# Layer-normed selective scan block gated by a top-2 expert mixture

A Trainium2 kernel in raw Bass, and a series of changes to it. Each change is traced through the code, then its result is given.

The kernel takes 2048 tokens in four chunks of 512 (`NCH`) and walks the inner dimension in eight tiles of 128 (`NT`), two tiles per trip of `in_pairs`. The Tensor engine does the projections, the expert products and the sums over states. The Scalar engine computes decays, SiLU and softplus terms, GPSIMD computes the drives and the expert sum, and the Vector engine runs convolution, scan and gating. The sync engine streams weight records into `w_rec`, expert and output weights into the two slots of `w_ring`, and spreads `dt` and `u` over partitions into `dt_rep` and `u_rep`. Everything is ordered by hand with counting semaphores, including waits between instructions of one engine.

## The inputs

The reference program's inputs, by name, type and shape:

~~~text
L0_attn_hidden_states: float32 [2, 1024, 512]
L0_attn_W_in: float32 [2048, 512]
L0_attn_conv_w: float32 [1024, 4]
L0_attn_conv_b: float32 [1024]
L0_attn_W_x: float32 [64, 1024]
L0_attn_W_dt: float32 [1024, 32]
L0_attn_b_dt: float32 [1024]
L0_attn_A_log: float32 [1024, 16]
L0_attn_D: float32 [1024]
L0_attn_W_out: float32 [512, 1024]
L0_ffn_gate_w: float32 [512, 8]
L0_ffn_expert_w: float32 [8, 512, 512]
~~~

## The kernel

This version passes the check below.

~~~python
from contextlib import ExitStack
import concourse.bass as bass
from concourse import mybir
F32 = mybir.dt.float32
ALU = mybir.AluOpType
ACT = mybir.ActivationFunctionType
AX_X = mybir.AxisListType.X
P = 128
BATCH, SEQ, H = 2, 1024, 512
D_IN, N, K, R, E = 1024, 16, 4, 32, 8
TOK = BATCH * SEQ
TC = 512
NCH = TOK // TC
PER_ROW = SEQ // TC
NT = D_IN // P
HK = H // P
TT = TC // P
NG = 4
NQ = N // NG
CH = P // NG
NR = P // CH
UNITS = NR * NQ
SSM = R + 2 * N
ONES_ROW = 64
RMS_EPS, LN_EPS = 1e-6, 1e-5
LNEXP, SILU = "natural_log_exp_and_others", "silu_and_others"
RING = 2
REP_DMAS = 2 * NG * NR
PAIRS = NT // 2
def scan_moe(nc, x, win, wdt0, wx, wring, gate_w, a_log, conv_w, conv_b, d_skip, bc_dram, out):
    with ExitStack() as ctx:
        def sb(name, *shape):
            return ctx.enter_context(nc.sbuf_tensor(name, [P, *shape], F32))
        def ps(name, *shape):
            return ctx.enter_context(nc.psum_tensor(name, [P, *shape], F32))
        def sem(name):
            return ctx.enter_context(nc.semaphore(name))
        xnT = sb("xnT", HK, TOK)
        ring = sb("ring", 2 * RING * NQ, TC)
        decay, drive = ring[:, 0:RING * NQ, :], ring[:, RING * NQ:, :]
        w_ring = sb("w_ring", 2, HK, H)
        w_rec = sb("w_rec", 2 * HK + 1, P)
        w_dt0 = sb("w_dt0", P)
        w_x = sb("w_x", NT, SSM)
        w_gate = sb("w_gate", HK, E)
        xy = sb("xy", 2, NT, TC)
        gate = sb("gate", 2, TC)
        moe = sb("moe", TT, H)
        dt_rep = sb("dt_rep", 2, NR, TC)
        u_rep = sb("u_rep", 2, NR, TC)
        b_all, c_all = sb("b_all", NQ, TC), sb("c_all", NQ, TC)
        x_pad = sb("x_pad", TC + K - 1)
        z = sb("z", 2, TC)
        halo = sb("halo", NT, K - 1)
        t_e, t_l = sb("t_e", TC), sb("t_l", TC)
        dt, u = sb("dt", TC), sb("u", TC)
        dt_in = sb("dt_in", TC)
        part = sb("part", 2, H)
        y_t = sb("y_t", TC)
        res = sb("res", H)
        state = sb("state", NT * UNITS)
        a_neg = sb("a_neg", NT * UNITS)
        cw, cb, dsk = sb("cw", NT * K), sb("cb", NT), sb("dsk", NT)
        ident = sb("ident", P)
        stack = sb("stack", CH)
        w_e = sb("w_e", 16, E)
        spare = [dt_rep[:, 1, r, :] for r in range(NR)]
        ident_i, stats, mv = spare[0][:, 0:P], spare[1][:, 0:96], spare[1][:, 96:128]
        stats, mv = stats.rearrange("p (k f) -> p k f", f=6), mv.rearrange("p (k f) -> p k f", f=2)
        nv, nl, nr, nt_, m1 = (spare[1][:, 128 + 16 * k:144 + 16 * k] for k in range(5))
        logit, rank, cmp_ = (spare[2][:, 128 * k:128 * (k + 1)].rearrange("p (t e) -> p t e", e=E) for k in range(3))
        ssm = sb("ssm", TT, SSM)
        sq = y_t[:, 0:TT * SSM].rearrange("p (t f) -> p t f", f=SSM)
        grp = sb("grp", TT, SSM // N)
        rv, rl, rr, rt = sb("rv", TT, 3), sb("rl", TT, 3), sb("rr", TT, 3), sb("rt", TT, 3)
        y_ps, f_ps = ps("y_ps", 2, TC), ps("f_ps", 2, TC)
        x_ps, g_ps, dt_ps, o_ps = ps("x_ps", TC), ps("g_ps", TC), ps("dt_ps", TC), ps("o_ps", TC)
        s_const = sem("s_const")
        s_x = [sem(f"s_x{g}") for g in range(NCH)]
        s_rec = sem("s_rec")
        s_wr = [sem(f"s_wr{s}") for s in range(2)]
        s_bc0 = sem("s_bc0")
        s_bc = sem("s_bc")
        s_rep = [sem(f"s_rep{s}") for s in range(2)]
        s_res = sem("s_res")
        s_out = sem("s_out")
        id_zero, id_ok = sem("id_zero"), sem("id_ok")
        stack_ok = sem("stack_ok")
        a_exp, a_ok = sem("a_exp"), sem("a_ok")
        dve_link, act_link = sem("dve_link"), sem("act_link")
        ln_v, ln_r = sem("ln_v"), sem("ln_r")
        xn_ok = sem("xn_ok")
        tr_mm, tr_ev = sem("tr_mm"), sem("tr_ev")
        lg_mm = sem("lg_mm")
        lg_d, lg_e, we_ok = sem("lg_d"), sem("lg_e"), sem("we_ok")
        x_mm, x_ev = sem("x_mm"), sem("x_ev")
        conv_ok = sem("conv_ok")
        x_ok = sem("x_ok")
        g_mm, g_ev, g_ok = sem("g_mm"), sem("g_ev"), sem("g_ok")
        ssm_mm, ssm_v, ssm_r = sem("ssm_mm"), sem("ssm_v"), sem("ssm_r")
        ssm_ok, ssmT_mm, dtin_ok = sem("ssm_ok"), sem("ssmT_mm"), sem("dtin_ok")
        dt_mm, dt_ln, dt_ok = sem("dt_mm"), sem("dt_ln"), sem("dt_ok")
        decay_ok = sem("decay_ok")
        drive_ok = sem("drive_ok")
        scan_ok = sem("scan_ok")
        prod_ok = sem("prod_ok")
        sum_ok = sem("sum_ok")
        gated = sem("gated")
        f_mm = sem("f_mm")
        f_ev = sem("f_ev")
        f_add = sem("f_add")
        moe_ok = sem("moe_ok")
        moe_clear = sem("moe_clear")
        o_mm, o_mul, o_add = sem("o_mm"), sem("o_mul"), sem("o_add")
        chunk_ready = sem("chunk_ready")
        x_t = x.rearrange("(n p) h -> n p h", p=P)
        out_t = out.rearrange("(n p) h -> n p h", p=P)
        b_rows = R + N
        block = ctx.enter_context(nc.Block())
        def in_pairs(eng, chunk_body):
            with eng.Fori(0, PAIRS - 1) as pr:
                chunk_body(pr, False)
            chunk_body(PAIRS - 1, True)
        @block.sync
        def _(sp):
            for dst, src in ((a_neg[:, :], a_log), (w_x[:, :, :], wx), (w_gate[:, :, :], gate_w),
                             (cw[:, :], conv_w), (cb[:, :], conv_b), (dsk[:, :], d_skip), (w_dt0[:, :], wdt0)):
                sp.dma_start(dst, src).then_inc(s_const, 16)
            for g in range(NCH):
                for i in range(TT):
                    sp.dma_start(ring[:, g * TT + i, :], x_t[g * TT + i]).then_inc(s_x[g], 16)
            sp.dma_start(w_rec[:, :, :], win[0]).then_inc(s_rec, 16)
            sp.dma_start(w_ring[:, 0, :, :], wring[0]).then_inc(s_wr[0], 16)
            for t in range(NT):
                sp.wait_ge(x_mm, t + 1)
                sp.wait_ge(s_rec, 16 * t + 16)
                sp.dma_start(w_rec[:, :, :], win[t + 1]).then_inc(s_rec, 16)
            def value(v):
                return v if isinstance(v, int) else sp.snap(v)
            def spread(s, stepped, used):
                sp.wait_ge(dt_ok, stepped)
                if used is not None:
                    sp.wait_ge(decay_ok, used)
                    sp.wait_ge(drive_ok, used)
                for src, dst in ((dt, dt_rep), (u, u_rep)):
                    for g in range(NG):
                        for r in range(NR):
                            sp.dma_start(dst[CH * g:CH * (g + 1), s, r, :],
                                         src[CH * r:CH * (r + 1), :]).then_inc(s_rep[s], 16)
            def store(c, i):
                k = TT * c + i
                sp.wait_ge(o_add, k + 1)
                sp.dma_start(out_t[k], moe[:, i, :]).then_inc(s_out, 16)
            def load_residual(c, i):
                k = TT * c + i
                sp.wait_ge(o_add, k)
                sp.dma_start(res[:, :], x_t[k]).then_inc(s_res, 16)
            def finish(c):
                for i in range(TT):
                    load_residual(c, i)
                    if i >= 1:
                        store(c, i - 1)
                store(c, TT - 1)
                if c < NCH - 1:
                    sp.wait_ge(o_mm, TT * (c + 1))
                    sp.dma_start(w_ring[:, 0, :, :], wring[0]).then_inc(s_wr[0], 16)
            for c in range(NCH):
                sp.wait_ge(dtin_ok, c + 1)
                sp.dma_start(bc_dram[c], dt_in[R:R + 2 * N, :]).then_inc(s_bc0, 16)
                sp.wait_ge(s_bc0, 16 * (c + 1))
                if c:
                    sp.wait_ge(prod_ok, RING + NR * NT * c)
                for k, dst in ((0, b_all), (N, c_all)):
                    for g in range(NG):
                        rows = bc_dram[c, k + NQ * g:k + NQ * (g + 1), :].rearrange("(o q) t -> o q t", o=1)
                        sp.dma_start(dst[CH * g:CH * (g + 1), :, :],
                                     rows.broadcast_to([CH, NQ, TC])).then_inc(s_bc, 16)
                spread(0, NT * c + 1, UNITS * (NT * c - 1) if c else None)
                if c:
                    finish(c - 1)
                def body(pr, last, c=c):
                    for s in range(2):
                        t = pr * 2 + s
                        n = NT * c + t
                        tiles, landed = value(n + 1), value(16 * (NT + n + 1))
                        x_tiles, experts = value(NT * (c + 1) + t + 1), value(TT * n)
                        stepped, used = value(n + 2), value(UNITS * n)
                        record, expert = value(t + 1), value(t + 1)
                        sp.wait_ge(g_mm, tiles)
                        if c < NCH - 1:
                            sp.wait_ge(x_mm, x_tiles)
                        sp.wait_ge(f_mm, experts)
                        sp.wait_ge(s_rec, landed)
                        if not (last and s == 1):
                            spread(1 - s, stepped, used)
                        sp.dma_start(w_rec[:, :, :], win[record]).then_inc(s_rec, 16)
                        sp.dma_start(w_ring[:, 1 - s, :, :], wring[expert]).then_inc(s_wr[1 - s], 16)
                for pr in range(PAIRS):
                    body(pr, pr == PAIRS - 1)
                sp.wait_ge(f_mm, TT * NT * (c + 1))
                sp.dma_start(w_ring[:, 1, :, :], wring[E + 1]).then_inc(s_wr[1], 16)
            finish(NCH - 1)
            sp.wait_ge(s_out, 16 * (TOK // P))
        @block.gpsimd
        def _(pool):
            pool.memset(ident_i[:, :], 0.0).then_inc(id_zero, 1)
            pool.wait_ge(id_zero, 1)
            pool.affine_select(out=ident[:, :], in_=ident_i[:, :], compare_op=ALU.not_equal, fill=1.0, base=0,
                               pattern=[[-1, P]], channel_multiplier=1).then_inc(id_ok, 1)
            pool.memset(moe[:, :, :], 0.0).then_inc(moe_clear, 1)
            pool.sem_inc(f_add, 2)
            for c in range(NCH):
                pool.wait_ge(s_bc, 16 * 2 * NG * (c + 1))
                pool.wait_ge(moe_clear, c + 1)
                def body(pr, last, c=c):
                    for s in range(2):
                        t = pr * 2 + s
                        for r in range(NR):
                            for q in range(NQ):
                                if r == 0 and q == 0:
                                    n = NT * c + t
                                    pool.wait_ge(prod_ok, NR * n + 1)
                                    pool.wait_ge(s_rep[s], 16 * REP_DMAS * (PAIRS * c + pr + 1))
                                elif q == 0:
                                    pool.wait_ge(prod_ok, NR * (NT * c + t) + r + 1)
                                pool.tensor_tensor(drive[:, NQ * (r % RING) + q, :], u_rep[:, s, r, :],
                                                   b_all[:, q, :], ALU.mult).then_inc(drive_ok, 1)
                            k = TT * (NT * c + t) + r
                            pool.wait_ge(f_ev, k + 3)
                            if c:
                                pool.wait_ge(f_add, k + 3 - TT)
                            else:
                                pool.wait_ge(f_add, k + 2)
                            pool.tensor_tensor(moe[:, r, :], moe[:, r, :], part[:, r % 2, :],
                                               ALU.add).then_inc(f_add, 1)
                in_pairs(pool, body)
                for i in range(TT):
                    k = TT * c + i
                    pool.wait_ge(o_mul, k + 1)
                    pool.wait_ge(s_res, 16 * (k + 1))
                    pool.tensor_tensor(moe[:, i, :], moe[:, i, :], res[:, :], ALU.add).then_inc(o_add, 1)
                if c < NCH - 1:
                    pool.wait_ge(s_out, 16 * TT * (c + 1))
                    pool.memset(moe[:, :, :], 0.0).then_inc(moe_clear, 1)
        @block.scalar
        def _(act):
            links = [0]
            act.sem_inc(f_ev, 2)
            act.preload_act_table_set(LNEXP)
            act.wait_ge(s_const, 16 * 7)
            act.activation(a_neg[:, :], a_neg[:, :], ACT.Exp).then_inc(a_exp, 1)
            def rsqrt_guess(src, tmp, dst, done, link_at):
                act.activation(tmp, src, ACT.Ln).then_inc(act_link, 1)
                act.wait_ge(act_link, link_at)
                act.activation(dst, tmp, ACT.Exp, scale=-0.5).then_inc(done, 1)
            act.wait_ge(ln_v, 1)
            links[0] += 1
            rsqrt_guess(nv, nl, nr, ln_r, links[0])
            for k in range(16):
                act.wait_ge(tr_mm, k + 1)
                act.copy(xnT[:, :, P * k:P * (k + 1)],
                         f_ps[:, k % 2, :].rearrange("p (k t) -> p k t", k=HK)).then_inc(tr_ev, 1)
            act.wait_ge(lg_d, 1)
            act.activation(w_e[:, :, :], logit[:, :, :], ACT.Exp).then_inc(lg_e, 1)
            def copy_x(c, t):
                j = NT * c + t
                act.wait_ge(x_mm, j + 1)
                act.wait_ge(conv_ok, j)
                act.copy(x_pad[:, K - 1:], x_ps[:, :]).then_inc(x_ev, 1)
            def silu_x(c, t, s):
                j = NT * c + t
                act.wait_ge(conv_ok, j + 1)
                act.activation(xy[:, c % 2, t, :], z[:, s, :], ACT.Silu).then_inc(x_ok, 1)
            act.preload_act_table_set(SILU)
            with act.Fori(0, PAIRS) as pr:
                for s in range(2):
                    copy_x(0, pr * 2 + s)
                    silu_x(0, pr * 2 + s, s)
            act.preload_act_table_set(LNEXP)
            def step_sizes(n, links_at):
                act.wait_ge(dt_mm, n + 1)
                act.wait_ge(dt_ok, n)
                act.activation(t_e[:, :], dt_ps[:, :], ACT.Abs).then_inc(act_link, 1)
                act.wait_ge(act_link, links_at + 1)
                act.activation(t_e[:, :], t_e[:, :], ACT.Exp, scale=-1.0).then_inc(act_link, 1)
                act.wait_ge(act_link, links_at + 2)
                act.activation(t_l[:, :], t_e[:, :], ACT.Ln, bias=1.0).then_inc(dt_ln, 1)
            def decays(c, t, pr, s, r):
                n = NT * c + t
                if r == 0:
                    act.wait_ge(s_rep[s], 16 * REP_DMAS * (PAIRS * c + pr + 1))
                act.wait_ge(sum_ok, NR * n + r + 1)
                for q in range(NQ):
                    act.activation(decay[:, NQ * (r % RING) + q, :], dt_rep[:, s, r, :], ACT.Exp,
                                   scale=a_neg[:, bass.ds(t * UNITS + r * NQ + q, 1)]).then_inc(decay_ok, 1)
            def weigh_expert(c, t, i):
                k = TT * (NT * c + t) + i
                act.wait_ge(f_mm, k + 1)
                act.wait_ge(f_add, k + 1)
                act.activation(part[:, i % 2, :], f_ps[:, i % 2, :], ACT.Copy,
                               scale=w_e[:, TT * c + i, bass.ds(t, 1)]).then_inc(f_ev, 1)
            act.wait_ge(a_ok, 1)
            act.wait_ge(we_ok, 1)
            for c in range(NCH):
                act.wait_ge(ssm_v, c + 1)
                links[0] += 1
                rsqrt_guess(rv[:, :, :], rl[:, :, :], rr[:, :, :], ssm_r, links[0])
                if c:
                    act.wait_ge(f_add, 2 + TT * NT * c)
                    act.preload_act_table_set(SILU)
                    act.activation(moe[:, :, :], moe[:, :, :], ACT.Silu).then_inc(moe_ok, 1)
                    act.preload_act_table_set(LNEXP)
                step_sizes(NT * c, links[0])
                links[0] += 2
                start = links[0]
                def body(pr, last, c=c, start=start):
                    for s in range(2):
                        t = pr * 2 + s
                        n = NT * c + t
                        decays(c, t, pr, s, 0)
                        act.wait_ge(g_mm, n + 1)
                        if s == 0:
                            act.wait_ge(gated, n)
                        act.copy(gate[:, s, :], g_ps[:, :]).then_inc(g_ev, 1)
                        if c < NCH - 1:
                            copy_x(c + 1, t)
                        decays(c, t, pr, s, 1)
                        if not (last and s == 1):
                            step_sizes(n + 1, start + 2 * t)
                        weigh_expert(c, t, 0)
                        decays(c, t, pr, s, 2)
                        weigh_expert(c, t, 1)
                        if s == 1:
                            act.preload_act_table_set(SILU)
                            if c < NCH - 1:
                                if c >= 1:
                                    act.wait_ge(o_mm, TT * c)
                                for v in range(2):
                                    silu_x(c + 1, pr * 2 + v, v)
                            act.wait_ge(g_ev, n + 1)
                            for v in range(2):
                                act.activation(gate[:, v, :], gate[:, v, :], ACT.Silu).then_inc(g_ok, 1)
                            act.preload_act_table_set(LNEXP)
                        decays(c, t, pr, s, 3)
                        weigh_expert(c, t, 2)
                        weigh_expert(c, t, 3)
                in_pairs(act, body)
                links[0] += 2 * (NT - 1)
            act.wait_ge(f_add, 2 + TT * NT * NCH)
            act.preload_act_table_set(SILU)
            act.activation(moe[:, :, :], moe[:, :, :], ACT.Silu).then_inc(moe_ok, 1)
        @block.vector
        def _(dve):
            links = [0]
            def link(ins):
                links[0] += 1
                ins.then_inc(dve_link, 1)
                dve.wait_ge(dve_link, links[0])
            def newton(v, r, t):
                link(dve.tensor_tensor(t, v, r, ALU.mult))
                link(dve.tensor_tensor(t, t, r, ALU.mult))
                link(dve.tensor_scalar(t, t, -0.5, 1.5, ALU.mult, ALU.add))
                link(dve.tensor_tensor(r, r, t, ALU.mult))
            dve.sem_inc(prod_ok, RING)
            dve.memset(dt_in[:, :], 1.0).then_inc(dve_link, 1)
            dve.memset(halo[:, :, :], 0.0).then_inc(dve_link, 1)
            links[0] += 2
            for g in range(NCH):
                dve.wait_ge(s_x[g], 16 * TT)
                for i in range(TT):
                    link_last = dve.bn_stats(stats[:, g * TT + i, :], ring[:, g * TT + i, :])
                    link_last.then_inc(dve_link, 1)
                    links[0] += 1
            dve.wait_ge(dve_link, links[0])
            for k in range(16):
                dve.bn_aggr(mv[:, k, :], stats[:, k, :]).then_inc(dve_link, 1)
                links[0] += 1
            dve.wait_ge(dve_link, links[0])
            link(dve.tensor_scalar(nv, mv[:, :, 1], LN_EPS, None, ALU.add))
            dve.sem_inc(ln_v, 1)
            dve.wait_ge(ln_r, 1)
            newton(nv, nr, nt_)
            for k in range(16):
                dve.tensor_scalar(ring[:, k, :], ring[:, k, :], mv[:, k, 0:1], nr[:, k:k + 1],
                                  ALU.subtract, ALU.mult).then_inc(xn_ok, 1)
            dve.wait_ge(id_ok, 1)
            link(dve.tensor_reduce(stack[:, :], ident[:, :].rearrange("p (g c) -> p c g", g=NG), AX_X, ALU.add))
            dve.sem_inc(stack_ok, 1)
            dve.wait_ge(a_exp, 1)
            dve.tensor_scalar(a_neg[:, :], a_neg[:, :], -1.0, None, ALU.mult).then_inc(a_ok, 1)
            dve.wait_ge(lg_mm, 1)
            link(dve.tensor_copy(logit[:, :, :], o_ps[:, 0:16 * E].rearrange("p (t e) -> p t e", e=E)))
            link(dve.tensor_reduce(m1, logit[:, :, :], AX_X, ALU.max))
            link(dve.memset(rank[:, :, :], 0.0))
            for e in range(E):
                if e:
                    dve.tensor_tensor(cmp_[:, :, 0:e], logit[:, :, e:e + 1].broadcast_to([P, 16, e]),
                                      logit[:, :, 0:e], ALU.is_gt).then_inc(dve_link, 1)
                    links[0] += 1
                dve.tensor_tensor(cmp_[:, :, e:E], logit[:, :, e:e + 1].broadcast_to([P, 16, E - e]),
                                  logit[:, :, e:E], ALU.is_ge).then_inc(dve_link, 1)
                links[0] += 1
                dve.wait_ge(dve_link, links[0])
                link(dve.tensor_tensor(rank[:, :, :], rank[:, :, :], cmp_[:, :, :], ALU.add))
            link(dve.tensor_tensor(logit[:, :, :], logit[:, :, :],
                                   m1.rearrange("p (t o) -> p t o", o=1).broadcast_to([P, 16, E]),
                                   ALU.subtract))
            dve.sem_inc(lg_d, 1)
            link(dve.tensor_scalar(rank[:, :, :], rank[:, :, :], 2.0, None, ALU.is_le))
            dve.wait_ge(lg_e, 1)
            link(dve.tensor_tensor(w_e[:, :, :], w_e[:, :, :], rank[:, :, :], ALU.mult))
            link(dve.tensor_reduce(m1, w_e[:, :, :], AX_X, ALU.add))
            link(dve.reciprocal(m1, m1))
            dve.tensor_tensor(w_e[:, :, :], w_e[:, :, :],
                              m1.rearrange("p (t o) -> p t o", o=1).broadcast_to([P, 16, E]),
                              ALU.mult).then_inc(we_ok, 1)
            def convolve(c, t, s, at):
                j = NT * c + t
                dve.wait_ge(x_ev, j + 1)
                dve.tensor_scalar(x_pad[:, 0:K - 1], halo[:, t, :], 1.0, None, ALU.mult).then_inc(dve_link, 1)
                dve.wait_ge(dve_link, at + 1)
                dve.tensor_scalar(halo[:, t, :], x_pad[:, TC:TC + K - 1], 1.0, None, ALU.mult).then_inc(dve_link, 1)
                if s == 0:
                    dve.wait_ge(x_ok, j)
                dve.tensor_scalar(z[:, s, :], x_pad[:, 0:TC], cw[:, bass.ds(t * K, 1)], cb[:, bass.ds(t, 1)],
                                  ALU.mult, ALU.add).then_inc(dve_link, 1)
                for k in range(1, K):
                    dve.wait_ge(dve_link, at + 2 + k)
                    last = dve.scalar_tensor_tensor(out=z[:, s, :], in0=x_pad[:, k:k + TC],
                                                    scalar=cw[:, bass.ds(t * K + k, 1)], in1=z[:, s, :],
                                                    op0=ALU.mult, op1=ALU.add)
                    last.then_inc(dve_link if k < K - 1 else conv_ok, 1)
            CONV_LINKS = K + 1
            dve.wait_ge(dve_link, links[0])
            with dve.Fori(0, PAIRS) as pr:
                for s in range(2):
                    convolve(0, pr * 2 + s, s, links[0] + CONV_LINKS * (pr * 2 + s))
            links[0] += CONV_LINKS * NT
            def step_sizes(c, t, prev_rep, tiles, at):
                n = NT * c + t
                dve.wait_ge(dt_ln, n + 1)
                dve.wait_ge(gated, tiles)
                dve.tensor_scalar(y_t[:, :], t_e[:, :], 1.0, -1.0, ALU.add, ALU.add).then_inc(dve_link, 1)
                dve.wait_ge(dve_link, at + 1)
                dve.tensor_tensor(t_e[:, :], t_e[:, :], y_t[:, :], ALU.subtract).then_inc(dve_link, 1)
                dve.wait_ge(dve_link, at + 2)
                dve.tensor_tensor(t_l[:, :], t_l[:, :], t_e[:, :], ALU.add).then_inc(dve_link, 1)
                dve.wait_ge(dve_link, at + 3)
                if prev_rep is not None:
                    dve.wait_ge(*prev_rep)
                dve.scalar_tensor_tensor(out=dt[:, :], in0=dt_ps[:, :], scalar=0.0, in1=t_l[:, :],
                                         op0=ALU.max, op1=ALU.add).then_inc(dve_link, 1)
                dve.wait_ge(dve_link, at + 4)
                dve.wait_ge(x_ok, NT * (c + 1))
                dve.tensor_tensor(u[:, :], dt[:, :], xy[:, c % 2, t, :], ALU.mult).then_inc(dt_ok, 1)
            DT_LINKS = 4
            def quad(c, t, s, r):
                n = NT * c + t
                m = NR * n + r
                lo = NQ * (r % RING)
                for q in range(NQ):
                    dve.wait_ge(decay_ok, UNITS * n + NQ * r + q + 1)
                    dve.wait_ge(drive_ok, UNITS * n + NQ * r + q + 1)
                    dve.tensor_tensor_scan(drive[:, lo + q, :], decay[:, lo + q, :], drive[:, lo + q, :],
                                           state[:, bass.ds(t * UNITS + r * NQ + q, 1)],
                                           ALU.mult, ALU.add).then_inc(scan_ok, 1)
                dve.wait_ge(scan_ok, NQ * (m + 1))
                dve.tensor_scalar(state[:, bass.ds(t * UNITS + r * NQ, NQ)], drive[:, lo:lo + NQ, TC - 1], 1.0, None,
                                  ALU.mult).then_inc(dve_link, 1)
                dve.tensor_tensor(decay[:, lo:lo + NQ, :], drive[:, lo:lo + NQ, :], c_all[:, :, :],
                                  ALU.mult).then_inc(prod_ok, 1)
            def gate_tile(c, t, s, at):
                n = NT * c + t
                dve.wait_ge(sum_ok, RING + NR * (n + 1))
                dve.wait_ge(gated, n)
                dve.scalar_tensor_tensor(out=y_t[:, :], in0=xy[:, c % 2, t, :], scalar=dsk[:, bass.ds(t, 1)],
                                         in1=y_ps[:, s, :], op0=ALU.mult, op1=ALU.add).then_inc(dve_link, 1)
                dve.wait_ge(dve_link, at + 1)
                dve.wait_ge(g_ok, n + 1)
                dve.tensor_tensor(xy[:, c % 2, t, :], y_t[:, :], gate[:, s, :], ALU.mult).then_inc(gated, 1)
            def out_tile(c, i):
                k = TT * c + i
                dve.wait_ge(o_mm, k + 1)
                dve.wait_ge(moe_ok, c + 1)
                dve.tensor_tensor(moe[:, i, :], o_ps[:, :], moe[:, i, :], ALU.mult).then_inc(o_mul, 1)
            for c in range(NCH):
                dve.wait_ge(ssm_mm, c + 1)
                flat = "p t f -> p (t f)"
                link(dve.tensor_copy(ssm[:, :, :].rearrange(flat), x_ps[:, 0:TT * SSM]))
                link(dve.tensor_tensor(sq[:, :, :], ssm[:, :, :], ssm[:, :, :], ALU.mult))
                link(dve.tensor_reduce(grp[:, :, :].rearrange(flat),
                                       sq[:, :, :].rearrange("p t (g f) -> p (t g) f", f=N), AX_X, ALU.add))
                link(dve.tensor_tensor(rv[:, :, 0], grp[:, :, 0], grp[:, :, 1], ALU.add))
                link(dve.tensor_scalar(rv[:, :, 0], rv[:, :, 0], 1.0 / R, RMS_EPS, ALU.mult, ALU.add))
                link(dve.tensor_scalar(rv[:, :, 1:3], grp[:, :, 2:4], 1.0 / N, RMS_EPS, ALU.mult, ALU.add))
                dve.sem_inc(ssm_v, 1)
                dve.wait_ge(ssm_r, c + 1)
                newton(rv[:, :, :].rearrange(flat), rr[:, :, :].rearrange(flat), rt[:, :, :].rearrange(flat))
                link(dve.tensor_tensor(ssm[:, :, 0:R], ssm[:, :, 0:R],
                                       rr[:, :, 0:1].broadcast_to([P, TT, R]), ALU.mult))
                for k in range(2):
                    lo = R + N * k
                    link(dve.tensor_tensor(ssm[:, :, lo:lo + N], ssm[:, :, lo:lo + N],
                                           rr[:, :, k + 1:k + 2].broadcast_to([P, TT, N]), ALU.mult))
                dve.sem_inc(ssm_ok, 1)
                if c:
                    out_tile(c - 1, 0)
                dve.wait_ge(ssmT_mm, c + 1)
                if c:
                    dve.wait_ge(s_bc0, 16 * c)
                dve.tensor_copy(dt_in[0:SSM, :], dt_ps[0:SSM, :]).then_inc(dtin_ok, 1)
                if c:
                    out_tile(c - 1, 1)
                if c % PER_ROW == 0:
                    link(dve.memset(state[:, :], 0.0))
                if (c + 1) % PER_ROW == 0:
                    link(dve.memset(halo[:, :, :], 0.0))
                step_sizes(c, 0, (s_rep[1], 16 * REP_DMAS * PAIRS * c) if c else None, NT * c, links[0])
                links[0] += DT_LINKS
                if c:
                    out_tile(c - 1, 2)
                    out_tile(c - 1, 3)
                dve.wait_ge(s_bc, 16 * 2 * NG * (c + 1))
                conv = CONV_LINKS if c < NCH - 1 else 0
                per_pair = 2 * (NR + DT_LINKS + conv + 1)
                start = links[0]
                def body(pr, last, c=c, conv=conv, start=start, per_pair=per_pair):
                    at = start + pr * per_pair
                    for s in range(2):
                        t = pr * 2 + s
                        quad(c, t, s, 0)
                        at = at + 1
                        if not (last and s == 1):
                            step_sizes(c, t + 1, (s_rep[s], 16 * REP_DMAS * (PAIRS * c + pr + 1)),
                                       NT * c + pr * 2, at)
                            at = at + DT_LINKS
                        quad(c, t, s, 1)
                        at = at + 1
                        if conv:
                            convolve(c + 1, t, s, at)
                            at = at + conv
                        quad(c, t, s, 2)
                        quad(c, t, s, 3)
                        at = at + 2
                    for s in range(2):
                        gate_tile(c, pr * 2 + s, s, at)
                        at = at + 1
                in_pairs(dve, body)
                links[0] = start + per_pair * PAIRS - DT_LINKS
            for i in range(TT):
                out_tile(NCH - 1, i)
        @block.tensor
        def _(pe):
            pe.sem_inc(sum_ok, RING)
            pe.wait_ge(id_ok, 1)
            for k in range(16):
                pe.wait_ge(xn_ok, k + 1)
                if k >= 2:
                    pe.wait_ge(tr_ev, k - 1)
                for h in range(HK):
                    last = pe.transpose(f_ps[:, k % 2, P * h:P * (h + 1)], ring[:, k, P * h:P * (h + 1)], ident[:, :])
                last.then_inc(tr_mm, 1)
            pe.wait_ge(s_const, 16 * 7)
            pe.wait_ge(tr_ev, 16)
            for k in range(16):
                for h in range(HK):
                    last = pe.matmul(o_ps[:, E * k:E * (k + 1)], xnT[:, h, P * k:P * (k + 1)], w_gate[:, h, :],
                                     start=(h == 0), stop=(h == HK - 1))
            last.then_inc(lg_mm, 1)
            def project_x(c, t):
                j = NT * c + t
                pe.wait_ge(x_ev, j)
                for h in range(HK):
                    last = pe.matmul(x_ps[:, :], w_rec[:, h, :], xnT[:, h, TC * c:TC * (c + 1)],
                                     start=(h == 0), stop=(h == HK - 1))
                last.then_inc(x_mm, 1)
            with pe.Fori(0, NT) as t:
                pe.wait_ge(s_rec, 16 * (t + 1))
                project_x(0, t)
            def step_sizes(n, w):
                pe.wait_ge(dt_ok, n)
                pe.matmul(dt_ps[:, :], w, dt_in[:, :], start=True, stop=True).then_inc(dt_mm, 1)
            def out_tile(c, i):
                k = TT * c + i
                if k >= 1:
                    pe.wait_ge(o_mul, k)
                if i == 0:
                    pe.wait_ge(gated, NT * (c + 1))
                for t in range(NT):
                    if i == 0 and t % HK == 0:
                        pe.wait_ge(s_wr[t // HK], 16 * (5 * c + 5))
                    last = pe.matmul(o_ps[:, :], xy[:, c % 2, t, P * i:P * (i + 1)], w_ring[:, t // HK, t % HK, :],
                                     start=(t == 0), stop=(t == NT - 1))
                last.then_inc(o_mm, 1)
            def expert(c, t, pr, s, i):
                k = TT * (NT * c + t) + i
                if i == 0:
                    pe.wait_ge(s_wr[s], 16 * (5 * c + pr + 1))
                pe.wait_ge(f_ev, k + 1)
                for h in range(HK):
                    lo = TC * c + P * i
                    last = pe.matmul(f_ps[:, i % 2, :], xnT[:, h, lo:lo + P], w_ring[:, s, h, :],
                                     start=(h == 0), stop=(h == HK - 1))
                last.then_inc(f_mm, 1)
            def sum_states(c, t, s, r):
                m = NR * (NT * c + t) + r
                if r == 0:
                    pe.wait_ge(gated, NT * c + t - s)
                pe.wait_ge(prod_ok, RING + m + 1)
                for q in range(NQ):
                    last = pe.matmul(y_ps[CH * r:CH * (r + 1), s, :], stack[:, :], decay[:, NQ * (r % RING) + q, :],
                                     start=(q == 0), stop=(q == NQ - 1))
                last.then_inc(sum_ok, 1)
            pe.wait_ge(stack_ok, 1)
            for c in range(NCH):
                pe.wait_ge(x_ok, NT * (c + 1))
                pe.wait_ge(x_ev, NT * (c + 1))
                for i in range(TT):
                    for t in range(NT):
                        last = pe.matmul(x_ps[:, SSM * i:SSM * (i + 1)], xy[:, c % 2, t, P * i:P * (i + 1)],
                                         w_x[:, t, :], start=(t == 0), stop=(t == NT - 1))
                last.then_inc(ssm_mm, 1)
                if c:
                    out_tile(c - 1, 0)
                pe.wait_ge(ssm_ok, c + 1)
                pe.wait_ge(dt_ok, NT * c)
                for i in range(TT):
                    last = pe.transpose(dt_ps[0:SSM, P * i:P * (i + 1)], ssm[:, i, :], ident[:, :])
                last.then_inc(ssmT_mm, 1)
                if c:
                    out_tile(c - 1, 1)
                pe.wait_ge(dtin_ok, c + 1)
                step_sizes(NT * c, w_dt0[:, :])
                if c:
                    out_tile(c - 1, 2)
                    out_tile(c - 1, 3)
                def body(pr, last, c=c):
                    for s in range(2):
                        t = pr * 2 + s
                        n = NT * c + t
                        pe.wait_ge(s_rec, 16 * (NT + n + 1))
                        pe.wait_ge(g_ev, n)
                        for h in range(HK):
                            mm = pe.matmul(g_ps[:, :], w_rec[:, HK + h, :], xnT[:, h, TC * c:TC * (c + 1)],
                                           start=(h == 0), stop=(h == HK - 1))
                        mm.then_inc(g_mm, 1)
                        if not (last and s == 1):
                            step_sizes(n + 1, w_rec[:, 2 * HK, :])
                        if c < NCH - 1:
                            project_x(c + 1, t)
                        for r in range(NR):
                            expert(c, t, pr, s, r)
                            sum_states(c, t, s, r)
                in_pairs(pe, body)
            for i in range(TT):
                out_tile(NCH - 1, i)
def kernel(**inputs):
    import numpy as np
    import concourse.bacc as bacc
    from concourse.bass_utils import run_bass_kernel_spmd
    v = {k.split("_", 2)[2] if k.startswith("L0") else k: np.asarray(a) for k, a in inputs.items()}
    f = np.float32
    w_in = v["W_in"].reshape(2, NT, P, HK, P).transpose(1, 4, 0, 3, 2).reshape(NT, P, 2 * HK, P)
    w_dt = np.zeros((NT, P, P), f)
    w_dt[:, :R] = v["W_dt"].reshape(NT, P, R).transpose(0, 2, 1)
    w_dt[:, ONES_ROW] = v["b_dt"].reshape(NT, P)
    rec = np.concatenate([w_in, np.roll(w_dt, -1, axis=0)[:, :, None]], axis=2)
    rec = np.concatenate([rec, rec[:1]])
    experts = v["expert_w"].reshape(E, HK, P, H).transpose(0, 2, 1, 3)
    w_out = v["W_out"].T.reshape(2, HK, P, H).transpose(0, 2, 1, 3)
    arrays = {
        "x": v["hidden_states"].reshape(TOK, H),
        "win": rec,
        "wdt0": w_dt[0],
        "wx": v["W_x"].reshape(SSM, NT, P).transpose(2, 1, 0),
        "wring": np.concatenate([experts, w_out]),
        "gate_w": v["gate_w"].reshape(HK, P, E).transpose(1, 0, 2),
        "a_log": v["A_log"].reshape(NT * NR, CH, NG, NQ).transpose(2, 1, 0, 3).reshape(P, NT * UNITS),
        "conv_w": v["conv_w"].reshape(NT, P, K).transpose(1, 0, 2).reshape(P, NT * K),
        "conv_b": v["conv_b"].reshape(NT, P).T,
        "d_skip": v["D"].reshape(NT, P).T,
    }
    arrays = {k: np.ascontiguousarray(a) for k, a in arrays.items()}
    nc = bacc.Bacc("TRN2", target_bir_lowering=False, num_devices=1)
    aps = [nc.dram_tensor(k, a.shape, F32, kind="ExternalInput").ap() for k, a in arrays.items()]
    bc = nc.dram_tensor("bc_rows", (NCH, 2 * N, TC), F32, kind="Internal").ap()
    out = nc.dram_tensor("out", (TOK, H), F32, kind="ExternalOutput").ap()
    scan_moe(nc, *aps, bc, out)
    r = run_bass_kernel_spmd(nc, [arrays], core_ids=[0])
    return r.results[0]["out"].reshape(BATCH, SEQ, H)
~~~

## The check

Each version is built for the chip and then run in the instruction-level simulator with its race detector on. The run must end, and the outputs must be finite and agree with the reference within bounds. A version can fail by a data race (a PSUM bank conflict among them), a semaphore race, a deadlock, NaN or inf, wrong values, a read of memory that it has not written, or a refusal by the build. The simulator fills memory that was never written with NaN and refuses most reads of bytes that still belong to an earlier tile.

## Change 1, to the kernel above

~~~diff
--- before.py
+++ after.py
@@ -135,13 +135,12 @@
                 sp.wait_ge(x_mm, t + 1)
                 sp.wait_ge(s_rec, 16 * t + 16)
                 sp.dma_start(w_rec[:, :, :], win[t + 1]).then_inc(s_rec, 16)
-            def value(v):
-                return v if isinstance(v, int) else sp.snap(v)
-            def spread(s, stepped, used):
-                sp.wait_ge(dt_ok, stepped)
-                if used is not None:
-                    sp.wait_ge(decay_ok, used)
-                    sp.wait_ge(drive_ok, used)
+            def spread(c, t, s):
+                n = NT * c + t
+                sp.wait_ge(dt_ok, n + 1)
+                if not (isinstance(n, int) and n < 2):
+                    sp.wait_ge(decay_ok, UNITS * (n - 1))
+                    sp.wait_ge(drive_ok, UNITS * (n - 1))
                 for src, dst in ((dt, dt_rep), (u, u_rep)):
                     for g in range(NG):
                         for r in range(NR):
@@ -175,28 +174,23 @@
                         rows = bc_dram[c, k + NQ * g:k + NQ * (g + 1), :].rearrange("(o q) t -> o q t", o=1)
                         sp.dma_start(dst[CH * g:CH * (g + 1), :, :],
                                      rows.broadcast_to([CH, NQ, TC])).then_inc(s_bc, 16)
-                spread(0, NT * c + 1, UNITS * (NT * c - 1) if c else None)
+                spread(c, 0, 0)
                 if c:
                     finish(c - 1)
                 def body(pr, last, c=c):
                     for s in range(2):
                         t = pr * 2 + s
                         n = NT * c + t
-                        tiles, landed = value(n + 1), value(16 * (NT + n + 1))
-                        x_tiles, experts = value(NT * (c + 1) + t + 1), value(TT * n)
-                        stepped, used = value(n + 2), value(UNITS * n)
-                        record, expert = value(t + 1), value(t + 1)
-                        sp.wait_ge(g_mm, tiles)
+                        sp.wait_ge(g_mm, n + 1)
                         if c < NCH - 1:
-                            sp.wait_ge(x_mm, x_tiles)
-                        sp.wait_ge(f_mm, experts)
-                        sp.wait_ge(s_rec, landed)
+                            sp.wait_ge(x_mm, NT * (c + 1) + t + 1)
+                        sp.wait_ge(f_mm, TT * n)
+                        sp.wait_ge(s_rec, 16 * (NT + n + 1))
                         if not (last and s == 1):
-                            spread(1 - s, stepped, used)
-                        sp.dma_start(w_rec[:, :, :], win[record]).then_inc(s_rec, 16)
-                        sp.dma_start(w_ring[:, 1 - s, :, :], wring[expert]).then_inc(s_wr[1 - s], 16)
-                for pr in range(PAIRS):
-                    body(pr, pr == PAIRS - 1)
+                            spread(c, t + 1, 1 - s)
+                        sp.dma_start(w_rec[:, :, :], win[t + 1]).then_inc(s_rec, 16)
+                        sp.dma_start(w_ring[:, 1 - s, :, :], wring[t + 1]).then_inc(s_wr[1 - s], 16)
+                in_pairs(sp, body)
                 sp.wait_ge(f_mm, TT * NT * (c + 1))
                 sp.dma_start(w_ring[:, 1, :, :], wring[E + 1]).then_inc(s_wr[1], 16)
             finish(NCH - 1)
@@ -436,10 +430,9 @@
                 for s in range(2):
                     convolve(0, pr * 2 + s, s, links[0] + CONV_LINKS * (pr * 2 + s))
             links[0] += CONV_LINKS * NT
-            def step_sizes(c, t, prev_rep, tiles, at):
+            def step_sizes(c, t, prev_rep, at):
                 n = NT * c + t
                 dve.wait_ge(dt_ln, n + 1)
-                dve.wait_ge(gated, tiles)
                 dve.tensor_scalar(y_t[:, :], t_e[:, :], 1.0, -1.0, ALU.add, ALU.add).then_inc(dve_link, 1)
                 dve.wait_ge(dve_link, at + 1)
                 dve.tensor_tensor(t_e[:, :], t_e[:, :], y_t[:, :], ALU.subtract).then_inc(dve_link, 1)
@@ -472,7 +465,6 @@
             def gate_tile(c, t, s, at):
                 n = NT * c + t
                 dve.wait_ge(sum_ok, RING + NR * (n + 1))
-                dve.wait_ge(gated, n)
                 dve.scalar_tensor_tensor(out=y_t[:, :], in0=xy[:, c % 2, t, :], scalar=dsk[:, bass.ds(t, 1)],
                                          in1=y_ps[:, s, :], op0=ALU.mult, op1=ALU.add).then_inc(dve_link, 1)
                 dve.wait_ge(dve_link, at + 1)
@@ -515,7 +507,7 @@
                     link(dve.memset(state[:, :], 0.0))
                 if (c + 1) % PER_ROW == 0:
                     link(dve.memset(halo[:, :, :], 0.0))
-                step_sizes(c, 0, (s_rep[1], 16 * REP_DMAS * PAIRS * c) if c else None, NT * c, links[0])
+                step_sizes(c, 0, (s_rep[1], 16 * REP_DMAS * PAIRS * c) if c else None, links[0])
                 links[0] += DT_LINKS
                 if c:
                     out_tile(c - 1, 2)
@@ -531,8 +523,7 @@
                         quad(c, t, s, 0)
                         at = at + 1
                         if not (last and s == 1):
-                            step_sizes(c, t + 1, (s_rep[s], 16 * REP_DMAS * (PAIRS * c + pr + 1)),
-                                       NT * c + pr * 2, at)
+                            step_sizes(c, t + 1, (s_rep[s], 16 * REP_DMAS * (PAIRS * c + pr + 1)), at)
                             at = at + DT_LINKS
                         quad(c, t, s, 1)
                         at = at + 1
~~~

The sync engine's tile loop is rolled through `in_pairs`, with `spread` computing its own wait counts, and the Vector engine's waits on `gated` in `step_sizes` and `gate_tile` are removed. Two things are to be checked: whether every overwrite of `y_t` follows the `gate_tile` multiply that reads it, and whether the rolled loop's wait counts and `win` and `wring` indices equal the unrolled ones.

`y_t` is read last by the multiply in `gate_tile`, which increments `gated`. `step_sizes` writes `y_t` only after `dt_ln`, which the Scalar engine raises behind its own `act.wait_ge(gated, n)` at `s == 0`. At a chunk start, `dt_mm` comes behind the Tensor engine's `pe.wait_ge(gated, NT * (c + 1))`. Those writes stay ordered.

The second `gate_tile` of a pair writes `y_t` directly behind the first one's multiply. For tile 1 it waits for `sum_ok` at 2 + 4 * 2 = 10, and the `sum_states` calls behind that count await `gated` at `NT * c + t - s`, which is 0. The `dve_link` wait in the first call covers its write, not its multiply. All operands start at partition 0, so by the Trainium skill's VectorE page the write is not held until earlier instructions finish. Nothing orders it after the read.

The rolled loop agrees: `spread(c, t + 1, 1 - s)` awaits `dt_ok` at n + 2 and 16 * n units, and both weight indices stay t + 1. The race on `y_t` remains.

Verdict: it fails with a data race.

Result: the version failed with a data race.

~~~text
RaceCondition: Single-core race (core 0)
WRITE(y_t) without proper synchronization with prior op READ(y_t) which is DVE instruction #229, but this WRITE is only synchronized with DVE instructions through #228.
Prior Instruction I-4817 : DVE TensorTensor wait:S[g_ok]>=R[DVE_tmp_4381] out=[dt.float32@xy_set:R[DVE_tmp_4809][[8192, 128], [1, 512]]] in=[dt.float32@y_t_set:[[512, 128], [1, 512]], dt.float32@gate_set:[[1024, 128], [1, 512]]] op=AluOpType.mult  update:S[gated]++1
[cut]
~~~

## Change 2, to the kernel above

~~~diff
--- before.py
+++ after.py
@@ -130,18 +130,18 @@
                 for i in range(TT):
                     sp.dma_start(ring[:, g * TT + i, :], x_t[g * TT + i]).then_inc(s_x[g], 16)
             sp.dma_start(w_rec[:, :, :], win[0]).then_inc(s_rec, 16)
-            sp.dma_start(w_ring[:, 0, :, :], wring[0]).then_inc(s_wr[0], 16)
-            for t in range(NT):
+            for s in range(2):
+                sp.dma_start(w_ring[:, s, :, :], wring[s]).then_inc(s_wr[s], 16)
+            with sp.Fori(0, NT) as t:
                 sp.wait_ge(x_mm, t + 1)
                 sp.wait_ge(s_rec, 16 * t + 16)
                 sp.dma_start(w_rec[:, :, :], win[t + 1]).then_inc(s_rec, 16)
-            def value(v):
-                return v if isinstance(v, int) else sp.snap(v)
-            def spread(s, stepped, used):
-                sp.wait_ge(dt_ok, stepped)
-                if used is not None:
-                    sp.wait_ge(decay_ok, used)
-                    sp.wait_ge(drive_ok, used)
+            def spread(c, t, s):
+                n = NT * c + t
+                sp.wait_ge(dt_ok, n + 1)
+                if not (isinstance(n, int) and n < 2):
+                    sp.wait_ge(decay_ok, UNITS * (n - 1))
+                    sp.wait_ge(drive_ok, UNITS * (n - 1))
                 for src, dst in ((dt, dt_rep), (u, u_rep)):
                     for g in range(NG):
                         for r in range(NR):
@@ -162,8 +162,9 @@
                         store(c, i - 1)
                 store(c, TT - 1)
                 if c < NCH - 1:
-                    sp.wait_ge(o_mm, TT * (c + 1))
-                    sp.dma_start(w_ring[:, 0, :, :], wring[0]).then_inc(s_wr[0], 16)
+                    for s in range(2):
+                        sp.wait_ge(o_mm, TT * (c + 1))
+                        sp.dma_start(w_ring[:, s, :, :], wring[s]).then_inc(s_wr[s], 16)
             for c in range(NCH):
                 sp.wait_ge(dtin_ok, c + 1)
                 sp.dma_start(bc_dram[c], dt_in[R:R + 2 * N, :]).then_inc(s_bc0, 16)
@@ -175,30 +176,25 @@
                         rows = bc_dram[c, k + NQ * g:k + NQ * (g + 1), :].rearrange("(o q) t -> o q t", o=1)
                         sp.dma_start(dst[CH * g:CH * (g + 1), :, :],
                                      rows.broadcast_to([CH, NQ, TC])).then_inc(s_bc, 16)
-                spread(0, NT * c + 1, UNITS * (NT * c - 1) if c else None)
+                spread(c, 0, 0)
                 if c:
                     finish(c - 1)
                 def body(pr, last, c=c):
                     for s in range(2):
                         t = pr * 2 + s
                         n = NT * c + t
-                        tiles, landed = value(n + 1), value(16 * (NT + n + 1))
-                        x_tiles, experts = value(NT * (c + 1) + t + 1), value(TT * n)
-                        stepped, used = value(n + 2), value(UNITS * n)
-                        record, expert = value(t + 1), value(t + 1)
-                        sp.wait_ge(g_mm, tiles)
+                        sp.wait_ge(g_mm, n + 1)
                         if c < NCH - 1:
-                            sp.wait_ge(x_mm, x_tiles)
-                        sp.wait_ge(f_mm, experts)
-                        sp.wait_ge(s_rec, landed)
+                            sp.wait_ge(x_mm, NT * (c + 1) + t + 1)
                         if not (last and s == 1):
-                            spread(1 - s, stepped, used)
-                        sp.dma_start(w_rec[:, :, :], win[record]).then_inc(s_rec, 16)
-                        sp.dma_start(w_ring[:, 1 - s, :, :], wring[expert]).then_inc(s_wr[1 - s], 16)
-                for pr in range(PAIRS):
-                    body(pr, pr == PAIRS - 1)
-                sp.wait_ge(f_mm, TT * NT * (c + 1))
-                sp.dma_start(w_ring[:, 1, :, :], wring[E + 1]).then_inc(s_wr[1], 16)
+                            sp.wait_ge(dt_mm, n + 2)
+                        sp.wait_ge(s_rec, 16 * (NT + n + 1))
+                        sp.dma_start(w_rec[:, :, :], win[t + 1]).then_inc(s_rec, 16)
+                        if not (last and s == 1):
+                            spread(c, t + 1, 1 - s)
+                        sp.wait_ge(f_mm, TT * (n + 1))
+                        sp.dma_start(w_ring[:, s, :, :], wring[t + 2]).then_inc(s_wr[s], 16)
+                in_pairs(sp, body)
             finish(NCH - 1)
             sp.wait_ge(s_out, 16 * (TOK // P))
         @block.gpsimd
@@ -417,9 +413,9 @@
             def convolve(c, t, s, at):
                 j = NT * c + t
                 dve.wait_ge(x_ev, j + 1)
-                dve.tensor_scalar(x_pad[:, 0:K - 1], halo[:, t, :], 1.0, None, ALU.mult).then_inc(dve_link, 1)
+                dve.tensor_copy(x_pad[:, 0:K - 1], halo[:, t, :]).then_inc(dve_link, 1)
                 dve.wait_ge(dve_link, at + 1)
-                dve.tensor_scalar(halo[:, t, :], x_pad[:, TC:TC + K - 1], 1.0, None, ALU.mult).then_inc(dve_link, 1)
+                dve.tensor_copy(halo[:, t, :], x_pad[:, TC:TC + K - 1]).then_inc(dve_link, 1)
                 if s == 0:
                     dve.wait_ge(x_ok, j)
                 dve.tensor_scalar(z[:, s, :], x_pad[:, 0:TC], cw[:, bass.ds(t * K, 1)], cb[:, bass.ds(t, 1)],
@@ -436,10 +432,9 @@
                 for s in range(2):
                     convolve(0, pr * 2 + s, s, links[0] + CONV_LINKS * (pr * 2 + s))
             links[0] += CONV_LINKS * NT
-            def step_sizes(c, t, prev_rep, tiles, at):
+            def step_sizes(c, t, prev_rep, at):
                 n = NT * c + t
                 dve.wait_ge(dt_ln, n + 1)
-                dve.wait_ge(gated, tiles)
                 dve.tensor_scalar(y_t[:, :], t_e[:, :], 1.0, -1.0, ALU.add, ALU.add).then_inc(dve_link, 1)
                 dve.wait_ge(dve_link, at + 1)
                 dve.tensor_tensor(t_e[:, :], t_e[:, :], y_t[:, :], ALU.subtract).then_inc(dve_link, 1)
@@ -515,7 +510,7 @@
                     link(dve.memset(state[:, :], 0.0))
                 if (c + 1) % PER_ROW == 0:
                     link(dve.memset(halo[:, :, :], 0.0))
-                step_sizes(c, 0, (s_rep[1], 16 * REP_DMAS * PAIRS * c) if c else None, NT * c, links[0])
+                step_sizes(c, 0, (s_rep[1], 16 * REP_DMAS * PAIRS * c) if c else None, links[0])
                 links[0] += DT_LINKS
                 if c:
                     out_tile(c - 1, 2)
@@ -531,8 +526,7 @@
                         quad(c, t, s, 0)
                         at = at + 1
                         if not (last and s == 1):
-                            step_sizes(c, t + 1, (s_rep[s], 16 * REP_DMAS * (PAIRS * c + pr + 1)),
-                                       NT * c + pr * 2, at)
+                            step_sizes(c, t + 1, (s_rep[s], 16 * REP_DMAS * (PAIRS * c + pr + 1)), at)
                             at = at + DT_LINKS
                         quad(c, t, s, 1)
                         at = at + 1
~~~

The sync loops are rolled, `w_ring` is refilled two experts ahead, `w_rec` is reloaded before `spread`, `convolve` uses `tensor_copy`, and `step_sizes` no longer waits on `gated`. Two things are to be checked: whether all matmuls reading the old `w_rec` record finish before its reload, and whether each `w_ring` slot's refills match the `s_wr` counts awaited in `expert` and `out_tile`.

Three matmul groups read a `w_rec` record: the gate product counts `g_mm`, `step_sizes(n + 1, w_rec[:, 2 * HK, :])` counts `dt_mm`, and `project_x(c + 1, t)` counts `x_mm`. The sync engine awaits n + 1, n + 2 and `NT * (c + 1) + t + 1`. Where it omits a wait, the Tensor engine omits that group too. Each increment sits on its group's last matmul, and the Trainium skill's TensorE page has matmuls complete in program order. `s_rec` at 16 * (8 + n + 1) equals the 9 + n loads already issued.

Slot 0 receives `wring` entries 0, 2, 4, 6, 8 and slot 1 receives 1, 3, 5, 7, 9: five each per chunk. `expert` awaits 5c + pr + 1 loads and `out_tile` 5c + 5. A refill follows `f_mm` at `TT * (n + 1)`, all four products of that slot's reader; a new chunk's first loads follow `o_mm` at `TT * (c + 1)`.

`step_sizes` writes `y_t` after `dt_ln`, raised behind the Scalar engine's `gated` wait, or at chunk starts behind `out_tile`'s. Each `tensor_copy` keeps one `dve_link` increment.

Verdict: it passes the check.

Result: the version passed the check.

## Change 3, on top of change 2

~~~diff
--- before.py
+++ after.py
@@ -460,14 +460,13 @@
                                            state[:, bass.ds(t * UNITS + r * NQ + q, 1)],
                                            ALU.mult, ALU.add).then_inc(scan_ok, 1)
                 dve.wait_ge(scan_ok, NQ * (m + 1))
-                dve.tensor_scalar(state[:, bass.ds(t * UNITS + r * NQ, NQ)], drive[:, lo:lo + NQ, TC - 1], 1.0, None,
-                                  ALU.mult).then_inc(dve_link, 1)
+                dve.tensor_copy(state[:, bass.ds(t * UNITS + r * NQ, NQ)], drive[:, lo:lo + NQ, TC - 1])\
+                   .then_inc(dve_link, 1)
                 dve.tensor_tensor(decay[:, lo:lo + NQ, :], drive[:, lo:lo + NQ, :], c_all[:, :, :],
                                   ALU.mult).then_inc(prod_ok, 1)
             def gate_tile(c, t, s, at):
                 n = NT * c + t
                 dve.wait_ge(sum_ok, RING + NR * (n + 1))
-                dve.wait_ge(gated, n)
                 dve.scalar_tensor_tensor(out=y_t[:, :], in0=xy[:, c % 2, t, :], scalar=dsk[:, bass.ds(t, 1)],
                                          in1=y_ps[:, s, :], op0=ALU.mult, op1=ALU.add).then_inc(dve_link, 1)
                 dve.wait_ge(dve_link, at + 1)
~~~

The carry into `state` in `quad` becomes a `tensor_copy`, and `gate_tile` no longer waits on `gated` before writing `y_t`. Two things are to be checked: whether the copy reads the last column of `drive` before GPSIMD refills it and still counts in `dve_link`, and whether `gate_tile` overwrites `y_t` only after the preceding tile's multiply has read it.

The copy follows `dve.wait_ge(scan_ok, NQ * (m + 1))`, so all four scans of the slot have finished. It stands ahead of the product in the Vector engine's strict FIFO queue, and GPSIMD refills the slot for unit m + 2 only at `prod_ok` = m + 3, which with the initial 2 includes product m. The copy carries one `dve_link` increment, matching the one that `body` adds to `at` for each `quad`. This place holds.

In a pair, `gate_tile` runs for s = 0 and then s = 1. The first call's multiply reads `y_t` and increments `gated`; the second call's first instruction writes `y_t`. Before that write stands only the wait on `sum_ok`, 2 + 4 * 2 = 10 for tile 1. The Tensor engine reaches 10 after awaiting `gated` at `NT * c + t - s` = 0, so that count says nothing about tile 0's multiply.

The wait on `g_ok` comes after the write, and the first call's `dve_link` wait covers its own write of `y_t`, not the multiply behind it. On the Vector engine, sharing a queue gives the order of issue, not the end of the read, so the second write of `y_t` races with the multiply.

Verdict: it fails with a data race.

Result: the version failed with a data race.

~~~text
RaceCondition: Single-core race (core 0)
WRITE(y_t) without proper synchronization with prior op READ(y_t) which is DVE instruction #229, but this WRITE is only synchronized with DVE instructions through #228.
Prior Instruction I-4830 : DVE TensorTensor wait:S[g_ok]>=R[DVE_tmp_4394] out=[dt.float32@xy_set:R[DVE_tmp_4822][[8192, 128], [1, 512]]] in=[dt.float32@y_t_set:[[512, 128], [1, 512]], dt.float32@gate_set:[[1024, 128], [1, 512]]] op=AluOpType.mult  update:S[gated]++1
[cut]
~~~

## Change 4, to the kernel above

~~~diff
--- before.py
+++ after.py
@@ -52,25 +52,23 @@
         x_pad = sb("x_pad", TC + K - 1)
         z = sb("z", 2, TC)
         halo = sb("halo", NT, K - 1)
-        t_e, t_l = sb("t_e", TC), sb("t_l", TC)
+        t_e, t_l, t_v = sb("t_e", TC), sb("t_l", TC), sb("t_v", TC)
         dt, u = sb("dt", TC), sb("u", TC)
         dt_in = sb("dt_in", TC)
         part = sb("part", 2, H)
         y_t = sb("y_t", TC)
-        res = sb("res", H)
+        res = sb("res", 2, H)
+        fin = sb("fin", 2, H)
         state = sb("state", NT * UNITS)
         a_neg = sb("a_neg", NT * UNITS)
         cw, cb, dsk = sb("cw", NT * K), sb("cb", NT), sb("dsk", NT)
-        ident = sb("ident", P)
+        ident, ident_i = sb("ident", P), sb("ident_i", P)
         stack = sb("stack", CH)
-        w_e = sb("w_e", 16, E)
-        spare = [dt_rep[:, 1, r, :] for r in range(NR)]
-        ident_i, stats, mv = spare[0][:, 0:P], spare[1][:, 0:96], spare[1][:, 96:128]
-        stats, mv = stats.rearrange("p (k f) -> p k f", f=6), mv.rearrange("p (k f) -> p k f", f=2)
-        nv, nl, nr, nt_, m1 = (spare[1][:, 128 + 16 * k:144 + 16 * k] for k in range(5))
-        logit, rank, cmp_ = (spare[2][:, 128 * k:128 * (k + 1)].rearrange("p (t e) -> p t e", e=E) for k in range(3))
-        ssm = sb("ssm", TT, SSM)
-        sq = y_t[:, 0:TT * SSM].rearrange("p (t f) -> p t f", f=SSM)
+        stats, mv = sb("stats", 16, 6), sb("mv", 16, 2)
+        nv, nl, nr, nt_ = sb("nv", 16), sb("nl", 16), sb("nr", 16), sb("nt_", 16)
+        logit, rank, cmp_, w_e = (sb(k, 16, E) for k in ("logit", "rank", "cmp_", "w_e"))
+        m1 = sb("m1", 16)
+        ssm, sq = sb("ssm", TT, SSM), sb("sq", TT, SSM)
         grp = sb("grp", TT, SSM // N)
         rv, rl, rr, rt = sb("rv", TT, 3), sb("rl", TT, 3), sb("rr", TT, 3), sb("rt", TT, 3)
         y_ps, f_ps = ps("y_ps", 2, TC), ps("f_ps", 2, TC)
@@ -82,8 +80,8 @@
         s_bc0 = sem("s_bc0")
         s_bc = sem("s_bc")
         s_rep = [sem(f"s_rep{s}") for s in range(2)]
-        s_res = sem("s_res")
-        s_out = sem("s_out")
+        s_res = [sem(f"s_res{s}") for s in range(2)]
+        s_out = [sem(f"s_out{s}") for s in range(2)]
         id_zero, id_ok = sem("id_zero"), sem("id_ok")
         stack_ok = sem("stack_ok")
         a_exp, a_ok = sem("a_exp"), sem("a_ok")
~~~

The scratch views carved from `dt_rep` and `y_t` become separate buffers, `t_v` and `fin` are added, `res` gains a second slot, and `s_res` and `s_out` become lists. Two things are to be checked: whether all uses of `res`, `s_res` and `s_out` agree with their new forms, and whether the `sb` allocations together fit the usable SBUF per partition.

`res` now has shape [128, 2, 512], while `sp.dma_start(res[:, :], x_t[k]).then_inc(s_res, 16)` and GPSIMD's `res[:, :]` still treat it as one [128, 512] tile. `s_res` and `s_out` are lists, yet `then_inc(s_out, 16)`, `pool.wait_ge(s_res, 16 * (k + 1))` and other lines still pass them as semaphores. The uses do not agree with the new forms. They lie in the engine blocks, which run after all the `sb` lines.

Per partition, `xnT`, `ring` and `xy` take 98304 bytes; `w_ring`, `dt_rep`, `u_rep` and the pair `b_all`, `c_all` take 65536; `moe` takes 8192. `gate`, `z`, `part`, `dt` and `u` add 16384, and `t_e`, `t_l`, `t_v`, `dt_in` and `y_t` add 10240. The remaining weights, `x_pad` and `halo` add 9452, and `res` 4096.

That makes 212204 bytes before `fin`. The Trainium skill's SBUF page leaves about 208 KiB after the descriptor scratch, about 212,800 bytes. Fewer than 800 bytes remain, and `fin = sb("fin", 2, H)` needs 4096, so allocation stops there first.

Verdict: the build refuses it.

Result: the version was refused by the build.

~~~text
AssertionError: ran out of SBUF while allocating tensor fin (dt.float32[128, 2, 512]); need 4096B, have 608B (base=228736, top=229344)
  line 686, in kernel: scan_moe(nc, *aps, bc, out)
  line 61, in scan_moe: fin = sb("fin", 2, H)
  line 33, in sb: return ctx.enter_context(nc.sbuf_tensor(name, [P, *shape], F32))
~~~

## Change 5, on top of change 2

~~~diff
--- before.py
+++ after.py
@@ -130,9 +130,8 @@
                 for i in range(TT):
                     sp.dma_start(ring[:, g * TT + i, :], x_t[g * TT + i]).then_inc(s_x[g], 16)
             sp.dma_start(w_rec[:, :, :], win[0]).then_inc(s_rec, 16)
-            for s in range(2):
-                sp.dma_start(w_ring[:, s, :, :], wring[s]).then_inc(s_wr[s], 16)
-            with sp.Fori(0, NT) as t:
+            sp.dma_start(w_ring[:, 0, :, :], wring[0]).then_inc(s_wr[0], 16)
+            for t in range(NT):
                 sp.wait_ge(x_mm, t + 1)
                 sp.wait_ge(s_rec, 16 * t + 16)
                 sp.dma_start(w_rec[:, :, :], win[t + 1]).then_inc(s_rec, 16)
@@ -162,9 +161,8 @@
                         store(c, i - 1)
                 store(c, TT - 1)
                 if c < NCH - 1:
-                    for s in range(2):
-                        sp.wait_ge(o_mm, TT * (c + 1))
-                        sp.dma_start(w_ring[:, s, :, :], wring[s]).then_inc(s_wr[s], 16)
+                    sp.wait_ge(o_mm, TT * (c + 1))
+                    sp.dma_start(w_ring[:, 0, :, :], wring[0]).then_inc(s_wr[0], 16)
             for c in range(NCH):
                 sp.wait_ge(dtin_ok, c + 1)
                 sp.dma_start(bc_dram[c], dt_in[R:R + 2 * N, :]).then_inc(s_bc0, 16)
@@ -186,15 +184,15 @@
                         sp.wait_ge(g_mm, n + 1)
                         if c < NCH - 1:
                             sp.wait_ge(x_mm, NT * (c + 1) + t + 1)
-                        if not (last and s == 1):
-                            sp.wait_ge(dt_mm, n + 2)
+                        sp.wait_ge(f_mm, TT * n)
                         sp.wait_ge(s_rec, 16 * (NT + n + 1))
-                        sp.dma_start(w_rec[:, :, :], win[t + 1]).then_inc(s_rec, 16)
                         if not (last and s == 1):
                             spread(c, t + 1, 1 - s)
-                        sp.wait_ge(f_mm, TT * (n + 1))
-                        sp.dma_start(w_ring[:, s, :, :], wring[t + 2]).then_inc(s_wr[s], 16)
+                        sp.dma_start(w_rec[:, :, :], win[t + 1]).then_inc(s_rec, 16)
+                        sp.dma_start(w_ring[:, 1 - s, :, :], wring[t + 1]).then_inc(s_wr[1 - s], 16)
                 in_pairs(sp, body)
+                sp.wait_ge(f_mm, TT * NT * (c + 1))
+                sp.dma_start(w_ring[:, 1, :, :], wring[E + 1]).then_inc(s_wr[1], 16)
             finish(NCH - 1)
             sp.wait_ge(s_out, 16 * (TOK // P))
         @block.gpsimd
@@ -413,9 +411,9 @@
             def convolve(c, t, s, at):
                 j = NT * c + t
                 dve.wait_ge(x_ev, j + 1)
-                dve.tensor_copy(x_pad[:, 0:K - 1], halo[:, t, :]).then_inc(dve_link, 1)
+                dve.tensor_scalar(x_pad[:, 0:K - 1], halo[:, t, :], 1.0, None, ALU.mult).then_inc(dve_link, 1)
                 dve.wait_ge(dve_link, at + 1)
-                dve.tensor_copy(halo[:, t, :], x_pad[:, TC:TC + K - 1]).then_inc(dve_link, 1)
+                dve.tensor_scalar(halo[:, t, :], x_pad[:, TC:TC + K - 1], 1.0, None, ALU.mult).then_inc(dve_link, 1)
                 if s == 0:
                     dve.wait_ge(x_ok, j)
                 dve.tensor_scalar(z[:, s, :], x_pad[:, 0:TC], cw[:, bass.ds(t * K, 1)], cb[:, bass.ds(t, 1)],
~~~

The `w_ring` refill returns to one expert ahead, `w_rec` is again reloaded after `spread` without the `dt_mm` wait, the prologue loop is unrolled, and `convolve` uses `tensor_scalar` copies. Two things are to be checked: whether the remaining waits cover every matmul reading `w_rec` before its reload, and whether each `w_ring` slot is free when refilled and its `s_wr` counts match `expert` and `out_tile`.

A `w_rec` record serves the gate matmuls, `project_x(c + 1, t)` and the `step_sizes` matmul for tile n + 1. The sync engine awaits `g_mm` at n + 1 and `x_mm` at `NT * (c + 1) + t + 1`. Then `spread(c, t + 1, 1 - s)` awaits `dt_ok` at n + 2. The Vector engine raises that count behind `dt_ln` at n + 2, which the Scalar engine raises behind `dt_mm` at n + 2, so the third reader has finished too. For `last and s == 1`, neither the spread nor that matmul exists. `s_rec` at 16 * (NT + n + 1) covers all 9 + n earlier loads.

Tile t loads `wring[t + 1]` into slot `1 - s` after `f_mm` at `TT * n`, when that slot's reader, expert t - 1, is done. At t = 0 of a later chunk, `finish(c - 1)` has already awaited `o_mm` at `TT * c`, which frees both slots.

Slot 0 receives entries 0, 2, 4, 6, 8. Slot 1 receives 1, 3, 5, 7 and, after `f_mm` at `TT * NT * (c + 1)`, entry 9. That gives pr + 1 loads for `expert` and five for `out_tile`. `convolve` keeps its five `dve_link` increments.

Verdict: it passes the check.

Result: the version passed the check.
